# A change to a kernel

A Trainium2 kernel in raw Bass. Each change is traced through the code before it is run; then its result is given, and at the end why.

## The inputs

From the reference program:

~~~python
kernel_name = 'mk_flamingo_gated_d2_seqx_r4_2cfd16'
~~~

The reference program's inputs, by name, type and shape:

~~~text
x: float32 [4, 512, 512]
ctx_1024: float32 [4, 512, 256]
g_xattn: float32 [2]
g_ffn: float32 [2]
L0_xattn_Wq: float32 [128, 256]
L0_xattn_bq: float32 [128]
L0_xattn_Wk: float32 [128, 256]
L0_xattn_bk: float32 [128]
L0_ffn_Wg: float32 [8, 512, 512]
L0_ffn_Wu: float32 [8, 512, 512]
L0_ffn_Wd: float32 [8, 512, 512]
L0_ffn_Ga: float32 [2, 512, 64]
L0_ffn_Gb: float32 [2, 64, 512]
L0_ffn_Ua: float32 [2, 512, 64]
L0_ffn_Ub: float32 [2, 64, 512]
L0_ffn_Da: float32 [2, 512, 64]
L0_ffn_Db: float32 [2, 64, 512]
L0_ffn_Wr: float32 [512, 8]
L0_ffn_temperature: float32 [1]
L1_xattn_Wq: float32 [512, 512]
L1_xattn_bq: float32 [512]
L1_xattn_Wk: float32 [256, 512]
L1_xattn_bk: float32 [512]
L1_xattn_Wv: float32 [256, 512]
L1_xattn_bv: float32 [512]
L1_xattn_Wkv_dca: float32 [256, 1024]
L1_xattn_bkv_dca: float32 [1024]
L1_xattn_qn_w: float32 [32]
L1_xattn_qn_b: float32 [32]
L1_xattn_kn_w: float32 [32]
L1_xattn_kn_b: float32 [32]
L1_xattn_kn_dca_w: float32 [32]
L1_xattn_kn_dca_b: float32 [32]
L1_xattn_Wo: float32 [512, 512]
L1_xattn_bo: float32 [512]
L1_ffn_rms_weight: float32 [512]
L1_ffn_router_w: float32 [512, 8]
L1_ffn_w_gate: float32 [8, 512, 256]
L1_ffn_w_up: float32 [8, 512, 256]
L1_ffn_w_down: float32 [8, 256, 512]
L1_ffn_sw_gate: float32 [512, 256]
L1_ffn_sw_up: float32 [512, 256]
L1_ffn_sw_down: float32 [256, 512]
~~~

## The kernel

This version passes the check below. Parts that the changes do not touch are left out, as marked.

~~~python
import concourse.bass as bass
from concourse import mybir
from contextlib import ExitStack
LOWER = 0.5 - 0.28768207245178085
CENTER = 0.36787944117144233
class Queue:
    def __init__(self, name):
        self.name, self.items, self.count = name, [], 0
    def op(self, fn, *waits, inc=True):
        self.items.append((fn, waits, (self.name, 1) if inc else None))
        self.count += inc
        return (self.name, self.count)
    def replay(self, eng, sems):
        seen = {}
        for fn, waits, inc in self.items:
            for name, value in waits:
                if value > seen.get(name, 0):
                    eng.wait_ge(sems[name], value)
                    seen[name] = value
            ins = fn(eng) if fn else None
            if inc:
                ins.then_inc(sems[inc[0]], inc[1])
class Turns:
    def __init__(self, places):
        self.places, self.at, self.free, self.held = places, 0, [()] * len(places), [False] * len(places)
    def take(self):
        i = next(j % len(self.places) for j in range(self.at, self.at + len(self.places))
                 if not self.held[j % len(self.places)])
        self.at = i + 1
        self.held[i] = True
        return i, self.places[i], self.free[i]
    def release(self, i, *tokens):
        self.free[i], self.held[i] = tokens, False
def flamingo(nc, a, out):
    f32, f32r = mybir.dt.float32, mybir.dt.float32r
    ALU, ACT, X_ = mybir.AluOpType, mybir.ActivationFunctionType, mybir.AxisListType.X
    P = 128
    SCALE = 32.0 ** -0.5
    pe, act, dve, pool, sp = (Queue(n) for n in ("pe", "act", "dve", "pool", "sp"))
    streams = {}
    def dma(dst, src, stream, *waits):
        sp.items.append((lambda e: e.dma_start(dst, src), waits, (stream, 16)))
        streams[stream] = streams.get(stream, 0) + 16
        return (stream, streams[stream])
    keep = ExitStack()
    def tensors(stack):
        return lambda name, shape, dt=f32: stack.enter_context(nc.sbuf_tensor(name, shape, dt))
    sb = tensors(keep)
    PS = keep.enter_context(nc.psum_tensor("PS", [P, 8, 512], f32))
    X = sb("X", [P, 16, 512])
    ident = sb("ident", [P, P])
    TG = sb("TG", [P, 4])
    graw = sb("graw", [P, 4])
    tinv = sb("tinv", [P, 2])
    RANK = sb("RANK", [P, 8])
    mhalf = sb("mhalf", [P, 64])
    WT = sb("WT", [P, 16, 8])
    st = sb("st", [P, 16, 6])
    mv = sb("mv", [P, 16, 2])
    vv = sb("vv", [P, 64])
    yy = sb("yy", [P, 64])
    tt_ = sb("tt_", [P, 64])
    rw, rs = [], []
    def barrier():
        for q in (pe, act, dve, pool, sp):
            q.items.append((None, tuple((o.name, o.count) for o in (pe, act, dve, pool) if o is not q), None))
    dma(graw[:, :], a["g"], "ld_c")
    cl = dma(tinv[:, 0:1], a["temp"], "ld_c")
    t = pool.op(lambda e: e.memset(ident[:, :], 0.0))
    t_id = pool.op(lambda e: e.affine_select(out=ident[:, :], in_=ident[:, :], compare_op=ALU.not_equal, fill=1.0,
                                             base=0, pattern=[[-1, P]], channel_multiplier=1), t)
    t_mh = pool.op(lambda e: e.memset(mhalf[:, :], -0.5))
    for i in range(8):
        t_rank = dve.op(lambda e, i=i: e.memset(RANK[:, i:i + 1], 8.0 - i))
    t_tg = act.op(lambda e: e.activation(TG[:, :], graw[:, :], ACT.Tanh), cl)
    t_ti = dve.op(lambda e: e.reciprocal(tinv[:, 1:2], tinv[:, 0:1]), cl)
    dve.items.append((None, (t_tg,), None))
    factors = Turns(list(range(4)))
    def rsqrt(var, eps, n, *waits, q=pool):
        i, _, free = factors.take()
        v, y, w = (x[:, 16 * i:16 * i + n] for x in (vv, yy, tt_))
        t = q.op(lambda e: e.tensor_scalar(v, var, eps, None, ALU.add), *waits)
        t = q.op(lambda e: e.tensor_tensor(y, v, mhalf[:, 0:n], ALU.pow), t, *free)
        t = q.op(lambda e: e.tensor_tensor(w, y, y, ALU.mult), t)
        t = q.op(lambda e: e.tensor_tensor(w, w, v, ALU.mult), t)
        t = q.op(lambda e: e.tensor_scalar(w, w, -0.5, 1.5, ALU.mult, ALU.add), t)
        return i, y, q.op(lambda e: e.tensor_tensor(y, y, w, ALU.mult), t)
    def rsqrt_of(src, scale, eps, n, q, t):
        i, _, free = factors.take()
        v, y, w = (x[:, 16 * i:16 * i + n] for x in (vv, yy, tt_))
        t = dve.op(lambda e: e.tensor_scalar(v, src, scale, eps, ALU.mult, ALU.add), t, *free)
        t = pool.op(lambda e: e.tensor_tensor(y, v, mhalf[:, 0:n], ALU.pow), t)
        if q is dve:
            for _ in range(2):
                yield
        t = q.op(lambda e: e.tensor_tensor(w, y, y, ALU.mult), t)
        t = q.op(lambda e: e.tensor_tensor(w, w, v, ALU.mult), t)
        t = q.op(lambda e: e.tensor_scalar(w, w, -0.5, 1.5, ALU.mult, ALU.add), t)
        return i, y, q.op(lambda e: e.tensor_tensor(y, y, w, ALU.mult), t)
    def row_stats(ts, *waits):
        for i in ts:
            s = dve.op(lambda e, i=i: e.bn_stats(st[:, i, :], X[:, i, :]), *waits)
        for i in ts:
            s = dve.op(lambda e, i=i: e.bn_aggr(mv[:, i, :], st[:, i, :]), s)
        return s
    def transpose4(src, banks, *waits):
        i, bank, free = banks.take()
        def fn(e):
            for c in range(4):
                last = e.transpose(PS[:, bank, c * P:(c + 1) * P], src(c), ident[:, :])
            return last
        return i, bank, pe.op(fn, *waits, *free)
    def mm3(e, out_, a_, b_, start, stop):
        e.matmul(out_, a_[0], b_[0], start=start, stop=False)
        e.matmul(out_, a_[0], b_[1], start=False, stop=False)
        return e.matmul(out_, a_[1], b_[0], start=False, stop=stop)
    def both(pair, *index):
        return tuple(x[index] for x in pair)
    def pair_of(sb, name, shape):
        return tuple(sb(name + h, shape, f32r) for h in "hl")
    ALL = slice(None)
    def split(dst, src, q, *waits):
        th = act.op(lambda e: e.activation(dst[0], src, ACT.Copy), *waits)
        return th, q.op(lambda e: e.tensor_tensor(dst[1], src, dst[0].bitcast(f32), ALU.subtract), th)
    def row_tools(sb, tag, NW, wide):
        WK_ = [sb(f"wrk{tag}{i}", [P, 512]) for i in range(NW)]
        gsum = [sb(f"gsum{tag}{i}", [P, 4, 16]) for i in range(4)]
        rows, stats = Turns(WK_), Turns(gsum)
        def head_norm(src, t, dst, *free, wide=wide):
            s3 = src[:, :].rearrange("p (h d) -> p h d", d=32)
            gi, gs, gfree = stats.take()
            def b32(v):
                return v.unsqueeze(2).to_broadcast([P, 16, 32])
            t = dve.op(lambda e: e.tensor_reduce(gs[:, 0, :], s3, axis=X_, op=ALU.add), t, *gfree)
            t = dve.op(lambda e: e.tensor_scalar(gs[:, 1, :], gs[:, 0, :], 1.0 / 32, None, ALU.mult), t)
            t = wide.op(lambda e: e.tensor_tensor(s3, s3, b32(gs[:, 1, :]), ALU.subtract), t)
            yield
            if wide is pool:
                yield
            i, sq, fr = rows.take()
# ... lines 141 to 144 left out
            rows.release(i, t)
            iq, y, t = yield from rsqrt_of(gs[:, 2, :], 1.0 / 32, 1e-6, 16, wide, t)
            if wide is pool:
                yield
            t = wide.op(lambda e: e.tensor_tensor(dst.rearrange("p (h d) -> p h d", d=32), s3, b32(y), ALU.mult),
                       t, *free)
            stats.release(gi, t)
            factors.release(iq, t)
            return t
        return rows, head_norm
    def rounds(*gens):
        gens = list(gens)
        while gens:
            gens = [g for g in gens if next(g, "done") != "done"]
    Kd = nc.dram_tensor("Kd", (4, 4, 2, P, 512), f32, kind="Internal").ap()
    Vd = nc.dram_tensor("Vd", (4, 512, 512), f32, kind="Internal").ap()
# ... lines 161 to 163 left out
    sb = tensors(ph)
    wqT, wkT = pair_of(sb, "wqT", [P, 2, P]), pair_of(sb, "wkT", [P, 2, P])
    bqk = sb("bqk", [P, 2])
    CT = [sb("CTa", [P, 2, 512])] * 2
    qT = [pair_of(sb, "qTa", [P, 512])] * 2
    kT = [pair_of(sb, "kTa", [P, 512])] * 2
    CY = [pair_of(sb, f"CY{i}", [P, 2, 768]) for i in range(2)]
    AT = [sb(f"ATa{i}", [P, 4, 512]) for i in range(2)]
    ATT = pair_of(sb, "ATTa", [P, 4, 512])
    XN = [sb(f"XNa{i}", [P, 512]) for i in range(2)]
    XT = pair_of(sb, "XTa", [P, 4, 512])
# ... lines 175 to 179 left out
    def load_ct(b):
        for c in range(2):
            ct_loaded[b] = dma(CT[0][:, c, :], a["ctxT"][b, c * P:(c + 1) * P, :], "ld_ct", *used_ct[0])
    def split_ct(b):
        s_ = b % 2
        for lo, to, n in ((0, 0, 512), (384, 512, 112), (496, 752, 16)):
            th, tl = split(both(CY[s_], ALL, ALL, slice(to, to + n)), CT[0][:, :, lo:lo + n], dve, ct_loaded[b],
                           *cy_used[s_], *cy_free[s_], *t_zero)
        used_ct[0] = (tl,)
        cy_ready[b] = (th, tl)
        if b < 3:
            load_ct(b + 1)
# ... lines 192 to 210 left out
    for c in CY:
        for x in c:
            t_zero.append(pool.op(lambda e, x=x: e.memset(x[:, :, 624:752].bitcast(f32), 0.0)))
    split_ct(0)
    w_free = []
# ... lines 216 to 219 left out
    def stats():
        for g in range(4):
            for i in range(4 * g, 4 * g + 4):
                t = row_stats([i], xl[i | 3])
                if i % 2:
                    yield
            sl = slice(4 * g, 4 * g + 4)
            i, y, r = rsqrt(mv[:, sl, 1], 1e-5, 4, t, t_mh)
            r = pool.op(lambda e, y=y, sl=sl: e.tensor_scalar(rstd0[:, sl], y, 1.0, None, ALU.mult), r)
            factors.release(i, r)
            r = pool.op(lambda e, sl=sl: e.tensor_tensor(nmr[:, sl], mv[:, sl, 0], rstd0[:, sl], ALU.mult), r)
            first[g] = pool.op(lambda e, sl=sl: e.tensor_scalar(nmr[:, sl], nmr[:, sl], -1.0, None, ALU.mult), r)
            yield
    def l0_front(b):
        s_, made = b % 2, []
        for j, (w, dst) in enumerate(((wqT, qT[s_]), (wkT, kT[s_]))):
            i, bank, free = banks.take()
            def fn(e, w=w, bank=bank):
                for c in range(2):
                    last = mm3(e, PS[:, bank, :], both(w, ALL, c), both(CY[s_], ALL, c, slice(0, 512)), c == 0, c == 1)
                return last
            made.append((i, bank, pe.op(fn, *w_split, *cy_ready[b], *free)))
# ... lines 242 to 253 left out
        for m in range(6):
# ... lines 255 to 260 left out
            if 1 <= m < 5:
# ... lines 262 to 264 left out
                t = dve.op(lambda e, k=k, bank=bank: e.tensor_reduce(
                    mx[:, 0, k:k + 1], PS[:, bank, :], axis=X_, op=ALU.max), t)
                t = dve.op(lambda e, k=k: e.tensor_scalar(mx[:, 1, k:k + 1], mx[:, 0, k:k + 1], -1.0, None, ALU.mult), t)
                done[n] = act.op(lambda e, k=k, n=n, bank=bank: e.activation(
                    AT[s_][:, n, :], PS[:, bank, :], ACT.Exp, bias=mx[:, 1, k:k + 1],
                    accum_out=sm[:, 0, k:k + 1]), t, *used_at[s_])
                banks.release(i, done[n])
            if m < 4:
                i, bank, free = banks.take()
                got[m] = i, bank, pe.op(lambda e, n=m, bank=bank: mm3(
                    e, PS[:, bank, :], both(qT[s_], ALL, slice(n * P, (n + 1) * P)), both(kT[s_], ALL), True, True),
                    th, tl, *free)
                used_qk[0] = (got[m][2],)
            yield
        l0_tok[b] = at
    def l0_back(b):
        s_ = b % 2
        tats, txt = [], []
        def normal(n):
            k = b * 4 + n
            return act.op(lambda e, k=k, n=n: e.activation(
                XN[n % 2][:, :], X[:, k, :], ACT.Identity, bias=nmr[:, k:k + 1], scale=rstd0[:, k:k + 1]),
                first[b], *xn_free[n % 2])
        def row(n, xn):
            i, bank, t = transpose4(lambda c: XN[n % 2][:, c * P:(c + 1) * P], banks, xn, t_id)
            xn_free[n % 2] = (t,)
            def drain():
                txt.extend(split(both(XT, ALL, ALL, slice(n * P, (n + 1) * P)),
                                 PS[:, bank, :].rearrange("p (c t) -> p c t", c=4), dve, t, *att_free[0]))
                banks.release(i, *txt[-2:])
            return drain
        def weights(c):
            i, bank, t = transpose4(lambda n: AT[s_][:, n, c * P:(c + 1) * P], banks, l0_tok[b])
            used_at[s_] = (t,)
            def drain():
                tats.extend(split(both(ATT, ALL, c), PS[:, bank, :], dve, t, *att_free[0]))
                banks.release(i, *tats[-2:])
            return drain
# ... lines 303 to 311 left out
            drain()
        while b not in l0_tok:
            yield
        for c in range(4):
            drain = weights(c)
            yield
            drain()
        yield
        for n in range(4):
            k = b * 4 + n
            i, bank, free = banks.take()
            for h in range(2):
                def fn(e, h=h, n=n, bank=bank):
                    for c in (2 * h, 2 * h + 1):
                        last = mm3(e, PS[:, bank, :], both(XT, ALL, c, slice(n * P, (n + 1) * P)),
                                   both(ATT, ALL, c), c == 0, c == 3)
                    return last
                t = pe.op(fn, *txt, *tats, *free)
                if n == 3 and h:
                    att_free[0] = (t,)
                yield
            x_ = dve.op(lambda e, k=k, bank=bank: e.scalar_tensor_tensor(
                X[:, k, :], PS[:, bank, :], TG[:, 0:1], X[:, k, :], ALU.mult, ALU.add), t, t_tg)
            banks.release(i, x_)
    KN = [sb("KN", [P, 4, 512])] * 2
    VO = [sb(f"VO{i}", [P, 512]) for i in range(2)]
    KH = [sb(f"KH{i}", [P, 512], f32r) for i in range(2)]
    KL = [sb(f"KL{i}", [P, 512], f32r) for i in range(2)]
    rows, head_norm = row_tools(sb, "a", 7, dve)
    Kb = Turns([6, 7])
    kn_free, vo_free, kh_free = [()], [(), ()], [(), ()]
    def keys_values(b):
        s_ = b % 2
        def key_tile(n):
            i, bank, free = Kb.take()
            t = project_tile(n, WK, WKd, bank, free)
            wi, wk, fr = rows.take()
            bias = bk3 if n == 3 else bk
            yield
            t = dve.op(lambda e: e.tensor_tensor(wk[:, :], PS[:, bank, :], bias[:, :], ALU.add), t, wl1, *fr)
            Kb.release(i, t)
            kn_t[n] = yield from head_norm(wk, t, KN[s_][:, n, :], *kn_free[0])
            rows.release(wi, kn_t[n])
        def value_tile(n):
            i, bank, free = Kb.take()
            t = project_tile(n, WV, WVd, bank, free)
            vo, bias = VO[n % 2], bv3 if n == 3 else bv
            yield
            t = dve.op(lambda e: e.tensor_tensor(vo[:, :], PS[:, bank, :], bias[:, :], ALU.add), t, wl1, *vo_free[n % 2])
            Kb.release(i, t)
            vo_free[n % 2] = (dma(Vd[b, n * P:(n + 1) * P, :], vo[:, :], f"st_v{n % 2}", t),)
            yield
        def project_tile(n, w, wd, bank, free):
            prods = [(w, n * P if n < 3 else 512, c) for c in range(2)]
            if n == 3:
                prods += [(wd, 640, c) for c in range(2)]
            def fn(e):
                for j, (w_, o, c) in enumerate(prods):
                    last = mm3(e, PS[:, bank, :], both(CY[s_], ALL, c, slice(o, o + P)), both(w_, ALL, c),
                               j == 0, j == len(prods) - 1)
                return last
            t = pe.op(fn, *w_free, *cy_ready[b], *free)
            cy_free[s_] = (t,)
            return t
        def key_group(g):
# ... lines 377 to 387 left out
            yield
            tl = pool.op(lambda e: e.tensor_tensor(
                kl[:, :], wk[:, :], kh[:, :].bitcast(f32), ALU.subtract), th, *kh_free[g % 2])
            rows.release(wi, tl)
            dma(Kd[b, g, 0], kh[:, :].bitcast(f32), f"st_k{g % 2}", th)
            kh_free[g % 2] = (dma(Kd[b, g, 1], kl[:, :].bitcast(f32), f"st_k{g % 2}", tl),)
            yield
        kn_t = [None] * 4
        for tile in (key_tile, value_tile):
            for n in range(4):
                active.append(tile(n))
                yield
        kv_done.append(b)
        while None in kn_t:
            yield
        for g in range(4):
# ... lines 404 to 406 left out
    def l0_all():
        for b in range(4):
            gens = [l0_back(b)] + ([l0_front(0)] if b == 0 else [])
            if b < 3:
                while b - 1 not in kv_done and b >= 1:
                    gens[:] = [g for g in gens if next(g, "done") != "done"]
                    yield
# ... lines 414 to 421 left out
    def kv_all():
        for b in range(4):
            while b not in cy_ready:
                yield
            for _ in keys_values(b):
                active[:] = [x for x in active if next(x, "done") != "done"]
                yield
        while active:
            active[:] = [x for x in active if next(x, "done") != "done"]
            yield
# ... lines 432 to 435 left out
    def router_top2(sc, mask, k, m_, *waits):
        sh = [P, 16, 8]
        def bc(v):
            return v[:, :].unsqueeze(2).to_broadcast(sh)
        rk = RANK[:, :].unsqueeze(1).to_broadcast(sh)
        t = waits
        for r in range(2):
            t = dve.op(lambda e: e.tensor_reduce(m_[:, :], sc[:, :, :], axis=X_, op=ALU.max), *t)
            t = dve.op(lambda e: e.tensor_tensor(k[:, :, :], sc[:, :, :], bc(m_), ALU.is_equal), t)
            t = dve.op(lambda e: e.tensor_tensor(k[:, :, :], k[:, :, :], rk, ALU.mult), t, t_rank)
            t = dve.op(lambda e: e.tensor_reduce(m_[:, :], k[:, :, :], axis=X_, op=ALU.max), t)
            t = dve.op(lambda e: e.tensor_tensor(k[:, :, :], k[:, :, :], bc(m_), ALU.is_equal), t)
            if r == 0:
                t = dve.op(lambda e: e.tensor_copy(mask[:, :, :], k[:, :, :]), t)
                t = (dve.op(lambda e: e.scalar_tensor_tensor(
                    sc[:, :, :], k[:, :, :], -10.0, sc[:, :, :], ALU.mult, ALU.add), t),)
            else:
                t = dve.op(lambda e: e.tensor_tensor(mask[:, :, :], mask[:, :, :], k[:, :, :], ALU.add), t)
        return t
    def moe(L, F, experts, n_router, weigh, scaled, lora):
        ph = ExitStack()
        sb = tensors(ph)
        NF = F // P
        rw[:] = [sb(f"rw{L}{i}", [P, 16, 8]) for i in range(6)]
        rs[:] = [sb(f"rs{L}{i}", [P, 16]) for i in range(4)]
        SCL, OFF = (sb(f"{n}{L}", [P, 16]) for n in ("SCL", "OFF"))
        HH = sb(f"HH{L}", [P, 4, 2048], f32r)
        HL = sb(f"HL{L}", [P, 4, 2048], f32r)
        W = {"g": [sb(f"Wg{L}{h}", [P, 4, F], f32r) for h in "hl"],
             "u": [sb(f"Wu{L}{h}", [P, 4, F], f32r) for h in "hl"],
             "d": [sb(f"Wd{L}{h}", [P, NF, 512], f32r) for h in "hl"]}
        STG = [sb(f"STG{L}{i}", [P, 4 * F]) for i in range(2)]
        SG = sb(f"SG{L}", [P, NF, 512])
        MT = [sb(f"MT{L}{i}", [P, 512]) for i in range(2)]
        MH = sb(f"MH{L}", [P, NF, 512], f32r)
        ML = sb(f"ML{L}", [P, NF, 512], f32r)
        RB = sb(f"RB{L}", [P, 4, 16], f32r)
        LG = sb(f"LG{L}", [P, 16, 8])
        RR = sb(f"RR{L}", [P, 4, 8])
        if scaled:
            rmsw = sb(f"rmsw{L}", [P, 4])
            rl = dma(rmsw[:, :], a["rmsw"], f"ld_r{L}")
        if lora:
            LA = sb(f"LA{L}", [64, 512])
            LB = sb(f"LB{L}", [64, 512])
        banks = Turns(list(range(8)))
        rl = dma(RR[:, :, :], a[f"router{L}"].rearrange("(c p) e -> p c e", p=P), f"ld_r{L}")
        slot_free = {"g": (), "u": (), "d": ()}
        ready = {}
        stage_free = [(), ()]
        lora_free = [()]
        nst = [0]
        def prep(e_, which):
            if e_ >= len(experts):
                return
            s_ = nst[0] % 2
            nst[0] += 1
            stg = STG[s_]
            src = experts[e_][which]
            cols = F if which in "gu" else 512
            t = dma(stg[:, :].rearrange("p (c f) -> p c f", f=cols), src.rearrange("(c p) f -> p c f", p=P),
                    f"ld_s{L}{s_}", *stage_free[s_])
            if lora and e_ < 2:
                dma(LA[:, :], a[f"lora_{which}a"][e_], f"ld_l{L}", *lora_free[0])
                tl = dma(LB[:, :], a[f"lora_{which}b"][e_], f"ld_l{L}", *lora_free[0])
                for c in range(4):
                    i, bank, free = banks.take()
                    tm = pe.op(lambda e, c=c, bank=bank: e.matmul(
                        PS[:, bank, :], LA[:, c * P:(c + 1) * P], LB[:, :], start=True, stop=True), tl, *free)
                    td = dve.op(lambda e, c=c, bank=bank, stg=stg: e.tensor_tensor(
                        stg[:, c * 512:(c + 1) * 512], PS[:, bank, :], stg[:, c * 512:(c + 1) * 512], ALU.add), tm, t)
                    banks.release(i, td)
                lora_free[0] = (tm,)
                t = td
            wh, wl_ = (w[:, :, :].rearrange("p c f -> p (c f)") for w in W[which])
            th = act.op(lambda e: e.activation(wh, stg[:, :], ACT.Copy), t, *slot_free[which])
            tl = dve.op(lambda e: e.tensor_tensor(wl_, stg[:, :], wh.bitcast(f32), ALU.subtract), th, *slot_free[which])
            stage_free[s_] = (tl,)
            ready[e_, which] = (th, tl)
        factor_ready = {}
        def factor_group(g):
            sl = slice(4 * g, 4 * g + 4)
            s = row_stats(range(4 * g, 4 * g + 4))
            iq, y, r = rsqrt(mv[:, sl, 1], 1e-5, 4, s)
            if scaled:
                r = pool.op(lambda e: e.tensor_tensor(OFF[:, sl], y, y, ALU.mult), r)
                r = pool.op(lambda e: e.tensor_tensor(OFF[:, sl], OFF[:, sl], mv[:, sl, 1], ALU.mult), r)
                iq2, y2, r = rsqrt(OFF[:, sl], 1e-6, 4, r)
                r = pool.op(lambda e: e.tensor_tensor(SCL[:, sl], y, y2, ALU.mult), r)
                factors.release(iq2, r)
            else:
                r = pool.op(lambda e: e.tensor_scalar(SCL[:, sl], y, 1.0, None, ALU.mult), r)
            factors.release(iq, r)
            r = pool.op(lambda e: e.tensor_tensor(OFF[:, sl], mv[:, sl, 0], SCL[:, sl], ALU.mult), r)
            factor_ready[g] = pool.op(lambda e: e.tensor_scalar(OFF[:, sl], OFF[:, sl], -1.0, None, ALU.mult), r)
        def to_parts(k, i, bank, t):
            if scaled:
                for c in range(4):
                    th = act.op(lambda e, c=c: e.activation(
                        HH[:, c, k * P:(k + 1) * P], PS[:, bank, c * P:(c + 1) * P], ACT.Copy,
                        scale=rmsw[:, c:c + 1]), t, rl)
                for c in range(4):
                    tl = dve.op(lambda e, c=c: e.scalar_tensor_tensor(
                        HL[:, c, k * P:(k + 1) * P], PS[:, bank, c * P:(c + 1) * P], rmsw[:, c:c + 1],
                        HH[:, c, k * P:(k + 1) * P].bitcast(f32), ALU.mult, ALU.subtract), th)
            else:
                th, tl = split(both((HH, HL), ALL, ALL, slice(k * P, (k + 1) * P)),
                               PS[:, bank, :].rearrange("p (c t) -> p c t", c=4), dve, t)
            banks.release(i, th, tl)
            hr[k // 4] = (th, tl)
        sg_free, mt_free = [()] * NF, [(), ()]
        m_free = [()] * NF
        nmt = [0]
        sg_t, m_t = {}, {}
        def gate(e_, j):
            wh, wl_ = W["g"]
            for f in range(NF):
                i, bank, free = banks.take()
                def fn(e, f=f, bank=bank):
                    for c in range(4):
                        rh_, rl_ = (h[:, c, j * 512:(j + 1) * 512] for h in (HH, HL))
                        fs = slice(f * P, (f + 1) * P)
                        e.matmul(PS[:, bank, :], wh[:, c, fs], rh_, start=c == 0, stop=False)
                        e.matmul(PS[:, bank, :], wh[:, c, fs], rl_, start=False, stop=False)
                        last = e.matmul(PS[:, bank, :], wl_[:, c, fs], rh_, start=False, stop=c == 3)
                    return last
                t = t_pe = pe.op(fn, *ready[e_, "g"], *hr[j], *free)
                yield
                t = act.op(lambda e, f=f, bank=bank: e.activation(SG[:, f, :], PS[:, bank, :], ACT.Silu),
                           t, *sg_free[f])
                sg_t[f] = t
                banks.release(i, t)
                if f == NF - 1:
                    slot_free["g"] = (t_pe,)
        def up(e_, j):
            wh, wl_ = W["u"]
            for f in range(NF):
                i, bank, free = banks.take()
                def fn(e, f=f, bank=bank):
                    for c in range(4):
                        rh_, rl_ = (h[:, c, j * 512:(j + 1) * 512] for h in (HH, HL))
                        fs = slice(f * P, (f + 1) * P)
                        e.matmul(PS[:, bank, :], wh[:, c, fs], rh_, start=c == 0, stop=False)
                        e.matmul(PS[:, bank, :], wh[:, c, fs], rl_, start=False, stop=False)
                        last = e.matmul(PS[:, bank, :], wl_[:, c, fs], rh_, start=False, stop=c == 3)
                    return last
                t = t_pe = pe.op(fn, *ready[e_, "u"], *free)
                yield
                n = nmt[0] % 2
                nmt[0] += 1
                tm = dve.op(lambda e, f=f, n=n, bank=bank: e.tensor_tensor(
                    MT[n][:, :], PS[:, bank, :], SG[:, f, :], ALU.mult), t, sg_t[f], *mt_free[n])
                banks.release(i, tm)
                sg_free[f] = (tm,)
                th = act.op(lambda e, f=f, n=n: e.activation(MH[:, f, :], MT[n][:, :], ACT.Copy), tm, *m_free[f])
                tl = pool.op(lambda e, f=f, n=n: e.tensor_tensor(
                    ML[:, f, :], MT[n][:, :], MH[:, f, :].bitcast(f32), ALU.subtract), th, *m_free[f])
                mt_free[n] = (tl,)
                m_t[f] = (th, tl)
                if f == NF - 1:
                    slot_free["u"] = (t_pe,)
        def down(e_, j, final):
            wh, wl_ = W["d"]
            for q in range(4):
                i, bank, free = banks.take()
                def fn(e, q=q, bank=bank):
                    for f in range(NF):
                        mh, ml = (m[:, f, q * P:(q + 1) * P] for m in (MH, ML))
                        e.matmul(PS[:, bank, :], mh, wh[:, f, :], start=f == 0, stop=False)
                        e.matmul(PS[:, bank, :], mh, wl_[:, f, :], start=False, stop=False)
                        last = e.matmul(PS[:, bank, :], ml, wh[:, f, :], start=False, stop=f == NF - 1)
                    return last
                waits = [w for f in range(NF) for w in m_t[f]]
                t = pe.op(fn, *ready[e_, "d"], *waits, *free)
                k = 4 * j + q
                w = WT[:, k, e_:e_ + 1] if e_ < n_router else TG[:, 3:4]
                tx = dve.op(lambda e, k=k, w=w, bank=bank: e.scalar_tensor_tensor(
                    X[:, k, :], PS[:, bank, :], w, X[:, k, :], ALU.mult, ALU.add), t, twt)
                banks.release(i, tx)
                if final:
                    dma(out[k * P:(k + 1) * P, :], X[:, k, :], "st_out", tx)
            for f in range(NF):
                m_free[f] = (t,)
            slot_free["d"] = (t,)
        hr = {}
        turned = None
        gens = [gate(0, 0), up(0, 0)]
        factor_group(0)
        for k in range(17):
            if k in (2, 6, 10):
                factor_group((k + 2) // 4)
            last = turned
            if k < 16:
                n = nmt[0] % 2
                nmt[0] += 1
                xn = act.op(lambda e, k=k, n=n: e.activation(
                    MT[n][:, :], X[:, k, :], ACT.Identity, bias=OFF[:, k:k + 1], scale=SCL[:, k:k + 1]),
                    factor_ready[k // 4], *mt_free[n])
                i, bank, t = transpose4(lambda c, n=n: MT[n][:, c * P:(c + 1) * P], banks, xn)
                mt_free[n] = (t,)
                turned = k, i, bank, t
            if last:
                to_parts(*last)
            if k == 1:
                rh = act.op(lambda e: e.activation(RB[:, :, 0:8], RR[:, :, :], ACT.Copy), rl)
                rlo = dve.op(lambda e: e.tensor_tensor(
                    RB[:, :, 8:16], RR[:, :, :], RB[:, :, 0:8].bitcast(f32), ALU.subtract), rh)
            if k in (1, 3):
                prep(0, "gu"[k // 2])
            if k > 4:
                while gens and next(gens[0], "done") == "done":
                    gens.pop(0)
        while gens:
            if next(gens[0], "done") == "done":
                gens.pop(0)
        prep(0, "d")
        i, rbank, rfree = banks.take()
        for j in range(4):
            i2, bank, free = banks.take()
            js = slice(j * 512, (j + 1) * 512)
            def fn(e, bank=bank, js=js):
                for c in range(4):
                    e.matmul(PS[0:16, bank, :], RB[:, c, :], HH[:, c, js], start=c == 0, stop=False)
                    last = e.matmul(PS[0:8, bank, :], RB[:, c, 0:8], HL[:, c, js], start=False, stop=c == 3)
                return last
            t = pe.op(fn, *hr[j], rh, rlo, *free)
            n = nmt[0] % 2
            nmt[0] += 1
            t = act.op(lambda e, n=n, bank=bank: e.activation(MT[n][0:16, :], PS[0:16, bank, :], ACT.Copy),
                       t, *mt_free[n])
            banks.release(i2, t)
            def fn(e, j=j, n=n):
                for c in range(4):
                    o = (4 * j + c) * 16
                    last = e.transpose(PS[:, rbank, o:o + 16], MT[n][0:16, c * P:(c + 1) * P], ident[0:16, 0:16])
                return last
            t = pe.op(fn, t, *rfree)
            mt_free[n] = (t,)
        lg = PS[:, rbank, 0:256].rearrange("p (k e) -> p k e", e=16)
        t2 = dve.op(lambda e: e.tensor_copy(LG[:, :, :], lg[:, :, 8:16]), t)
        t2 = dve.op(lambda e: e.tensor_tensor(LG[:, :, :], lg[:, :, 0:8], LG[:, :, :], ALU.add), t2)
        banks.release(i, t2)
        twt, _ = weigh(LG[:, :, :], t2)
        def all_of(gen):
            for _ in gen:
                pass
        steps = [(e_, j) for e_ in range(len(experts)) for j in range(4)]
        for n, (e_, j) in enumerate(steps):
            nxt = steps[n + 1] if n + 1 < len(steps) else None
            if nxt:
                all_of(gate(*nxt))
                if nxt[1] == 3:
                    prep(nxt[0] + 1, "g")
            down(e_, j, L == 1 and e_ == len(experts) - 1)
            if j == 3:
                prep(e_ + 1, "d")
            if nxt:
                all_of(up(*nxt))
                if nxt[1] == 3:
                    prep(nxt[0] + 1, "u")
        barrier()
        ph.close()
    def bc8(v):
        return v[:, :].unsqueeze(2).to_broadcast([P, 16, 8])
    def weigh0(lg, t):
        z, s_, w, fb, k, mask = rw
        a_, b_, c_, d_ = rs
        t = tf = dve.op(lambda e: e.tensor_scalar(z[:, :, :], lg, tinv[:, 1:2], None, ALU.mult), t, t_ti)
        t = act.op(lambda e: e.activation(s_[:, :, :], z[:, :, :], ACT.Tanh, scale=0.5), t)
        t = dve.op(lambda e: e.tensor_scalar(s_[:, :, :], s_[:, :, :], 1.0, 0.5, ALU.add, ALU.mult), t)
        t1 = dve.op(lambda e: e.tensor_scalar(z[:, :, :], s_[:, :, :], LOWER, None, ALU.is_ge), t)
        t2 = dve.op(lambda e: e.tensor_scalar(mask[:, :, :], s_[:, :, :], 0.5, None, ALU.is_le), t)
        t3 = dve.op(lambda e: e.tensor_scalar(k[:, :, :], s_[:, :, :], CENTER, None, ALU.subtract), t)
        t3 = dve.op(lambda e: e.scalar_tensor_tensor(
            k[:, :, :], k[:, :, :], -1.0, k[:, :, :], ALU.mult, ALU.max), t3)
# ... lines 711 to 714 left out
        t = dve.op(lambda e: e.tensor_reduce(a_[:, :], w[:, :, :], axis=X_, op=ALU.add), t)
        tn = dve.op(lambda e: e.tensor_scalar(b_[:, :], a_[:, :], 1e-8, None, ALU.is_lt), t)
        t = dve.op(lambda e: e.tensor_copy(s_[:, :, :], fb[:, :, :]), tb)
        t = router_top2(fb, mask, k, c_, t)
        t = dve.op(lambda e: e.tensor_tensor(s_[:, :, :], s_[:, :, :], mask[:, :, :], ALU.mult), t)
        t = dve.op(lambda e: e.tensor_reduce(c_[:, :], s_[:, :, :], axis=X_, op=ALU.add), t)
        t = dve.op(lambda e: e.tensor_scalar(c_[:, :], c_[:, :], 1e-8, None, ALU.max), t)
        t = dve.op(lambda e: e.reciprocal(c_[:, :], c_[:, :]), t)
        t = dve.op(lambda e: e.tensor_tensor(c_[:, :], c_[:, :], b_[:, :], ALU.mult), t, tn)
# ... lines 724 to 727 left out
        t = dve.op(lambda e: e.tensor_reduce(c_[:, :], w[:, :, :], axis=X_, op=ALU.add), t)
        t = dve.op(lambda e: e.tensor_scalar(c_[:, :], c_[:, :], 1e-8, None, ALU.max), t)
        t = dve.op(lambda e: e.reciprocal(c_[:, :], c_[:, :]), t)
        t = dve.op(lambda e: e.tensor_scalar(c_[:, :], c_[:, :], TG[:, 2:3], None, ALU.mult), t)
        return dve.op(lambda e: e.tensor_tensor(WT[:, :, :], w[:, :, :], bc8(c_), ALU.mult), t), tf
    def weigh1(lg, t):
# ... lines 734 to 746 left out
        t = dve.op(lambda e: e.reciprocal(c_[:, :], c_[:, :]), t)
        t = dve.op(lambda e: e.tensor_scalar(c_[:, :], c_[:, :], TG[:, 3:4], None, ALU.mult), t)
        return dve.op(lambda e: e.tensor_tensor(WT[:, :, :], w[:, :, :], bc8(c_), ALU.mult), t), tf
    moe(0, 512, [{"g": a["Wg0"][e_], "u": a["Wu0"][e_], "d": a["Wd0"][e_]} for e_ in range(8)],
        8, weigh0, False, True)
    ph = ExitStack()
    sb = tensors(ph)
    NPB = 3
    Wq, Wo = pair_of(sb, "Wq1", [P, 4, 512]), pair_of(sb, "Wo1", [P, 4, 512])
    bq, bt = (sb(f"{n}1", [P, 512]) for n in ("bq", "bt"))
    XS = pair_of(sb, "XS1", [P, 4, 512])
    QN = [sb(f"QN1{i}", [P, 4, 512]) for i in range(2)]
    V = [sb(f"V1{i}", [P, 4, 512]) for i in range(2)]
    TH = [sb("TH", [P, 512], f32r)]
    TL = [sb("TL", [P, 512], f32r)]
    QS = [sb(f"QS{i}", [96, 4, 512], f32r) for i in range(2)]
    KS = [sb(f"KS{i}", [96, 4, 512], f32r) for i in range(2)]
    Pt = [sb(f"Pt{i}", [P, 2, 512]) for i in range(NPB)]
    PT = [sb(f"PT{i}", [P, 2, 512]) for i in range(2)]
    CX = pair_of(sb, "CX1", [P, 4, 512])
    mxs = sb("mxs", [P, 4, 2, 4])
    ssum = sb("ssum", [P, 4, 6])
    RS = [sb(f"RS1{i}", [P, 4, 2, 4]) for i in range(2)]
    rows, head_norm = row_tools(sb, "b", 7, pool)
    w2_raw = ((V[1], Wq, "Wq1"), (QN[1], Wo, "Wo1"))
    w2_loaded = [dma(raw[:, :, :], a[name].rearrange("(c p) f -> p c f", p=P), "ld_w2" + name)
# ... lines 773 to 775 left out
    def split_w2(j):
        w2[j] = split(both(w2_raw[j][1], ALL, ALL, ALL), w2_raw[j][0][:, :, :], dve, w2_loaded[j])
# ... lines 778 to 787 left out
    def xrows(b):
        for k in range(4 * b, 4 * b + 4):
            s = row_stats([k])
            yield
        iq, y, r = rsqrt(mv[:, 4 * b:4 * b + 4, 1], 1e-5, 4, s)
        yield
        yield
# ... lines 795 to 797 left out
        for n in range(5):
            if n < 4:
                if n:
                    wi, wk, fr = rows.take()
                xn = dve.op(lambda e, n=n, wk=wk: e.tensor_scalar(
                    wk[:, :], X[:, 4 * b + n, :], mv[:, 4 * b + n, 0:1], y[:, n:n + 1], ALU.subtract, ALU.mult), r, *fr)
                now = wi, wk, xn
            if n:
                i, bank, t = transpose4(lambda c, wk=last[1]: wk[:, c * P:(c + 1) * P], Mb, last[2])
                rows.release(last[0], t)
                def drain(n=n - 1, i=i, bank=bank, t=t):
                    ts = split(both(XS, ALL, ALL, slice(n * P, (n + 1) * P)),
                               PS[:, bank, :].rearrange("p (c t) -> p c t", c=4), dve, t, *free_of["xt"])
                    xs_t.extend(ts)
                    Mb.release(i, *ts)
                drains.append(drain)
            last = now
            yield "stop"
        factors.release(iq, xn)
        tok["xs", b], tok["read", b] = xs_t, xn
    def queries(b):
        tok["v", b] = dma(V[b % 2][:, :, :], Vd[b].rearrange("(n p) f -> p n f", p=P), f"ld_v{b % 2}",
                          *kv_stored, *v_free[b % 2])
        for n in range(4):
            i, bank, free = Mb.take()
            for c in range(4):
                t = pe.op(lambda e, n=n, c=c, bank=bank: mm3(
                    e, PS[:, bank, :], both(XS, ALL, c, slice(n * P, (n + 1) * P)), both(Wq, ALL, c), c == 0, c == 3),
                    *tok["xs", b], *w2[0], *free)
                if c < 3:
                    yield
            free_of["xt"] = (t,)
            def drain(n=n, i=i, bank=bank, t=t):
                wi, wk, fr = rows.take()
                td = dve.op(lambda e: e.tensor_tensor(wk[:, :], PS[:, bank, :], bq[:, :], ALU.add), t, wl2, *fr)
                Mb.release(i, td)
                norms.append(norm_tile(b, n, wi, wk, td))
            drains.append(drain)
            yield "stop"
    def norm_tile(b, n, wi, wk, td):
        td = yield from head_norm(wk, td, QN[b % 2][:, n, :], *free_of[f"qn{b % 2}"],
                                  wide=pool if b else dve)
        rows.release(wi, td)
        tok["qn", b] = td
        if n == 3:
            tok["full", b] = True
    def stacks(b, g):
        s_ = g % 2
        for p, part in enumerate((0, 0, 1)):
            tk = dma(KS[s_][32 * p:32 * p + 32, :, :].bitcast(f32),
                     Kd[b, g, part].rearrange("(h r) t -> r h t", r=32), f"ks{s_}", *kv_stored, *stack_free[s_])
        i, bank, t = transpose4(lambda n: QN[b % 2][:, n, g * P:(g + 1) * P], Tb, tok["qn", b])
        if g == 3:
            free_of[f"qn{b % 2}"] = (t,)
        wi, wk, fr = rows.take()
        ty = act.op(lambda e: e.activation(
            wk[:, :], PS[:, bank, :], ACT.Identity, bias=lnp[:, 1:2], scale=lnp[:, 0:1]), t, t_lnp, *fr)
        Tb.release(i, ty)
        TH_, TL_ = TH[0], TL[0]
        yield
        th = act.op(lambda e: e.activation(TH_[:, :], wk[:, :], ACT.Copy), ty, *free_of["th"])
        yield
        tl = pool.op(lambda e: e.tensor_tensor(
            TL_[:, :], wk[:, :], TH_[:, :].bitcast(f32), ALU.subtract), th, *free_of["th"])
        rows.release(wi, tl)
        for p, part, t in ((0, TH_, th), (2, TH_, th), (1, TL_, tl)):
            for hl in range(4):
                td = dma(QS[s_][32 * p:32 * p + 32, hl, :].bitcast(f32), part[32 * hl:32 * hl + 32, :].bitcast(f32),
                         f"qs{s_}", t, *stack_free[s_])
        free_of["th"] = (td,)
        tok["stack", b, g] = (tk, td)
        yield
    fast, slow, tails, factor_rows = [], [], [], []
    units = [(b, g, q, pr) for b in range(4) for g in range(4) for q in range(4) for pr in range(2)]
    def scores(n):
# ... lines 873 to 875 left out
        def fn(e):
            for j in range(2):
                last = e.matmul(PS[:, bk_[j], :], QS[s_][:, 2 * pr + j, q * P:(q + 1) * P],
                                KS[s_][:, 2 * pr + j, :], start=True, stop=True)
            return last
# ... lines 881 to 886 left out
        t1 = dve.op(lambda e: e.tensor_reduce(mxs[:, m, 0, 2:4], PS[:, b0:b0 + 2, 496:512], axis=X_, op=ALU.max), t)
        t1 = dve.op(lambda e: e.tensor_scalar(mxs[:, m, 1, :], mxs[:, m, 0, :], -SCALE, None, ALU.mult), t1)
        tok["max", n] = (t1, i, b0, old)
    def exponentials(n):
        m, pb = n % 4, Pt[n % NPB]
        t1, i, b0, old = tok["max", n]
        for j in range(2):
            act.op(lambda e, j=j: e.activation(
                pb[:, j, 0:496], PS[:, b0 + j, 0:496], ACT.Exp, bias=mxs[:, m, 1, j:j + 1], scale=SCALE,
                accum_out=ssum[:, m, j:j + 1]), t1, *p_free[n % NPB], *old)
            te = act.op(lambda e, j=j: e.activation(
                pb[:, j, 496:512], PS[:, b0 + j, 496:512], ACT.Exp, bias=mxs[:, m, 1, 2 + j:3 + j], scale=SCALE,
                accum_out=ssum[:, m, 2 + j:3 + j]), t1)
        Sb.release(i, te)
        tok["exp", n] = te
# ... lines 902 to 928 left out
    def turn(n):
        pb, pt = Pt[n % NPB], PT[n % 2]
        for j in range(2):
            i, bank, t = transpose4(lambda c, j=j: pb[:, j, c * P:(c + 1) * P], Tb, *tok["p", n])
            if j == 0:
                t_ = act.op(lambda e, j=j, bank=bank: e.activation(pt[:, j, :], PS[:, bank, :], ACT.Copy),
                            t, *pt_free[n % 2])
            else:
                t_ = dve.op(lambda e, j=j, bank=bank: e.tensor_copy(pt[:, j, :], PS[:, bank, :]),
                            t, *pt_free[n % 2])
# ... lines 939 to 947 left out
        def fn(e):
            for c in range(4):
                for j in range(2):
                    h = 2 * pr + j
                    last = e.matmul(PS[32 * h:32 * h + 32, bank, q * P:(q + 1) * P],
                                    V[b % 2][:, c, (4 * g + h) * 32:(4 * g + h) * 32 + 32],
                                    pt[:, j, c * P:(c + 1) * P], start=c == 0, stop=c == 3,
                                    tile_position=(0, 32 * h))
            return last
# ... lines 957 to 965 left out
    def mixed(b, g, wi, wk, t):
        while b and ("projected", b - 1) not in tok:
            yield
        ts = split(both(CX, ALL, g), wk[:, :], pool, t, *free_of["cx"])
        rows.release(wi, *ts)
        tok["cxt", b] = ts
    def project(b, ring=Mb):
        for n in range(4):
            tb = pool.op(lambda e, k=4 * b + n: e.tensor_tensor(X[:, k, :], X[:, k, :], bt[:, :], ALU.add),
                         tok["read", b], t_bt)
            i, bank, free = ring.take()
            for c in range(4):
                t = pe.op(lambda e, n=n, c=c, bank=bank: mm3(
                    e, PS[:, bank, :], both(CX, ALL, c, slice(n * P, (n + 1) * P)), both(Wo, ALL, c), c == 0, c == 3),
                    *tok["cxt", b], *w2[1], *free)
                if c < 3:
                    yield
            if n == 3:
                free_of["cx"] = (t,)
            def drain(n=n, k=4 * b + n, i=i, bank=bank, t=t, tb=tb):
                if n == 3:
                    tok["projected", b] = True
                t_ = dve.op(lambda e: e.scalar_tensor_tensor(
                    X[:, k, :], PS[:, bank, :], TG[:, 1:2], X[:, k, :], ALU.mult, ALU.add), t, tb)
                ring.release(i, t_)
            drains.append(drain)
            yield "stop"
    def drain_all():
        while drains:
            drains.pop(0)()
    def run(gen):
        for y in gen:
            drain_all()
            if y == "stop":
                norms[:] = [x for x in norms if next(x, "done") != "done"]
# ... lines 1001 to 1008 left out
    free_of["qn1"] = w2[1]
    t_bt = dve.op(lambda e: e.tensor_scalar(bt[:, :], bt[:, :], TG[:, 1:2], None, ALU.mult), wl2)
    rounds(stacks(0, 0))
    slow.append(xrows(1))
    def advance(gens, times=1):
        for _ in range(times):
            while gens:
                y = next(gens[0], "done")
                if y == "stop":
                    return
                if y != "done":
                    break
                gens.pop(0)
    def finish(gens):
        while gens:
            drain_all()
            advance(gens)
        drain_all()
    scores(0)
    for n in range(len(units) + 3):
        m = n % 32
        if n < len(units):
            b, g, q, pr = units[n]
            exponentials(n)
        if 1 <= n <= len(units):
            small(n - 1)
        if n + 1 < len(units):
            scores(n + 1)
        drain_all()
        if 2 <= n <= len(units) + 1:
            turn(n - 2)
        if n >= 3:
            mix(n - 3)
        if n < len(units):
            if m % 8 == 0 and g < 3:
                fast.append(stacks(b, g + 1))
            if m == 4 and b:
                slow.append(project(b - 1))
            if m == (4 if b else 0) and b < 3:
                slow.append(queries(b + 1))
                if b < 2:
                    slow.append(xrows(b + 2))
            if m == 25 and b < 3:
                while ("full", b + 1) not in tok:
                    drain_all()
                    advance(slow)
                    norms[:] = [x for x in norms if next(x, "done") != "done"]
                fast.append(stacks(b + 1, 0))
            advance(factor_rows)
            norms[:] = [x for x in norms if next(x, "done") != "done"]
            advance(fast)
            advance(slow, 2 if m >= 4 or not b else 1)
            advance(tails)
        else:
            advance(factor_rows)
    slow.append(project(3, Tb))
    finish(fast)
    finish(tails)
    finish(slow)
    barrier()
    ph.close()
    experts = [{"g": a["Wg1"][e_], "u": a["Wu1"][e_], "d": a["Wd1"][e_]} for e_ in range(8)]
    experts.append({"g": a["sg"], "u": a["su"], "d": a["sd"]})
    moe(1, 256, experts, 8, weigh1, True, False)
    sems = {n: keep.enter_context(nc.semaphore("s_" + n)) for n in ("pe", "act", "dve", "pool", *streams)}
    with keep:
        block = keep.enter_context(nc.Block())
        @block.sync
        def _(eng):
            sp.replay(eng, sems)
            eng.wait_ge(sems["st_out"], streams["st_out"])
        @block.tensor
        def _(eng):
            pe.replay(eng, sems)
        @block.scalar
        def _(eng):
            act.replay(eng, sems)
        @block.vector
        def _(eng):
            dve.replay(eng, sems)
        @block.gpsimd
        def _(eng):
            pool.replay(eng, sems)
def kernel(**inputs):
    import numpy as np
# ... lines 1094 to 1096 left out
    def rows(x, n=128):
        return np.broadcast_to(x.reshape(1, -1), (n, x.size))
    def per_head(x):
        return np.stack([x[..., 0:32], x[..., 32:64]])
# ... lines 1101 to 1130 left out
    arrays = {"in_" + n: np.ascontiguousarray(x) for n, x in arrays.items()}
    nc = bacc.Bacc("TRN2", target_bir_lowering=False, num_devices=1)
    aps = {n[3:]: nc.dram_tensor(n, x.shape, mybir.dt.from_np(x.dtype), kind="ExternalInput").ap()
           for n, x in arrays.items()}
    out = nc.dram_tensor("out_0", (2048, 512), mybir.dt.float32, kind="ExternalOutput").ap()
# ... lines 1136 to 1139 left out
~~~

## The check

Each version is built for the chip and then run in the instruction-level simulator with its race detector on. The run must end, and the outputs must be finite and agree with the reference within bounds. A version can fail by a data race, a semaphore race, a deadlock, NaN or inf, wrong values, a read of memory that it has not written, or a refusal by the build. The simulator fills memory that was never written with NaN and refuses most reads of bytes that still belong to an earlier tile. The race detector takes semaphore waits and drains, with what follows from them, as order. Queue order serves between TensorE's matmuls and transposes, except in the row-tile case below; on another engine it does not order a compute instruction's write after an earlier compute instruction's read, whatever the distance. It also counts as data races, when nothing orders them, two engines on one PSUM bank and 32-partition quadrant, reads included; two matmuls from different row tiles of one tiling mode into one bank and quadrant; and two Pool instructions in which different Q7 cores both read or both write the same 16 partitions, the cores being counted from each operand's start partition. A wait on an engine's compute instruction covers its earlier compute instructions. Most reads of SBUF or PSUM bytes last written under another tensor's name are refused, padding included.

## Change 1, to the kernel above

~~~diff
--- before.py
+++ after.py
@@ -103,6 +103,25 @@
         for i in ts:
             s = dve.op(lambda e, i=i: e.bn_aggr(mv[:, i, :], st[:, i, :]), s)
         return s
+    SCL, OFF = (sb(n, [P, 16]) for n in ("SCL", "OFF"))
+    factor_ready = {}
+    def factor_group(g, scaled):
+        sl = slice(4 * g, 4 * g + 4)
+        if g in factor_ready:
+            return
+        s = row_stats(range(4 * g, 4 * g + 4), ("dve", dve.count))
+        iq, y, r = rsqrt(mv[:, sl, 1], 1e-5, 4, s)
+        if scaled:
+            r = pool.op(lambda e: e.tensor_tensor(OFF[:, sl], y, y, ALU.mult), r)
+            r = pool.op(lambda e: e.tensor_tensor(OFF[:, sl], OFF[:, sl], mv[:, sl, 1], ALU.mult), r)
+            iq2, y2, r = rsqrt(OFF[:, sl], 1e-6, 4, r)
+            r = pool.op(lambda e: e.tensor_tensor(SCL[:, sl], y, y2, ALU.mult), r)
+            factors.release(iq2, r)
+        else:
+            r = pool.op(lambda e: e.tensor_scalar(SCL[:, sl], y, 1.0, None, ALU.mult), r)
+        factors.release(iq, r)
+        r = pool.op(lambda e: e.tensor_tensor(OFF[:, sl], mv[:, sl, 0], SCL[:, sl], ALU.mult), r)
+        factor_ready[g] = pool.op(lambda e: e.tensor_scalar(OFF[:, sl], OFF[:, sl], -1.0, None, ALU.mult), r)
     def transpose4(src, banks, *waits):
         i, bank, free = banks.take()
         def fn(e):
@@ -333,6 +352,9 @@
             x_ = dve.op(lambda e, k=k, bank=bank: e.scalar_tensor_tensor(
                 X[:, k, :], PS[:, bank, :], TG[:, 0:1], X[:, k, :], ALU.mult, ALU.add), t, t_tg)
             banks.release(i, x_)
+        yield
+        if b < 3:
+            factor_group(b, False)
     KN = [sb("KN", [P, 4, 512])] * 2
     VO = [sb(f"VO{i}", [P, 512]) for i in range(2)]
     KH = [sb(f"KH{i}", [P, 512], f32r) for i in range(2)]
@@ -458,7 +480,6 @@
         NF = F // P
         rw[:] = [sb(f"rw{L}{i}", [P, 16, 8]) for i in range(6)]
         rs[:] = [sb(f"rs{L}{i}", [P, 16]) for i in range(4)]
-        SCL, OFF = (sb(f"{n}{L}", [P, 16]) for n in ("SCL", "OFF"))
         HH = sb(f"HH{L}", [P, 4, 2048], f32r)
         HL = sb(f"HL{L}", [P, 4, 2048], f32r)
         W = {"g": [sb(f"Wg{L}{h}", [P, 4, F], f32r) for h in "hl"],
@@ -512,22 +533,6 @@
             tl = dve.op(lambda e: e.tensor_tensor(wl_, stg[:, :], wh.bitcast(f32), ALU.subtract), th, *slot_free[which])
             stage_free[s_] = (tl,)
             ready[e_, which] = (th, tl)
-        factor_ready = {}
-        def factor_group(g):
-            sl = slice(4 * g, 4 * g + 4)
-            s = row_stats(range(4 * g, 4 * g + 4))
-            iq, y, r = rsqrt(mv[:, sl, 1], 1e-5, 4, s)
-            if scaled:
-                r = pool.op(lambda e: e.tensor_tensor(OFF[:, sl], y, y, ALU.mult), r)
-                r = pool.op(lambda e: e.tensor_tensor(OFF[:, sl], OFF[:, sl], mv[:, sl, 1], ALU.mult), r)
-                iq2, y2, r = rsqrt(OFF[:, sl], 1e-6, 4, r)
-                r = pool.op(lambda e: e.tensor_tensor(SCL[:, sl], y, y2, ALU.mult), r)
-                factors.release(iq2, r)
-            else:
-                r = pool.op(lambda e: e.tensor_scalar(SCL[:, sl], y, 1.0, None, ALU.mult), r)
-            factors.release(iq, r)
-            r = pool.op(lambda e: e.tensor_tensor(OFF[:, sl], mv[:, sl, 0], SCL[:, sl], ALU.mult), r)
-            factor_ready[g] = pool.op(lambda e: e.tensor_scalar(OFF[:, sl], OFF[:, sl], -1.0, None, ALU.mult), r)
         def to_parts(k, i, bank, t):
             if scaled:
                 for c in range(4):
@@ -620,10 +625,10 @@
         hr = {}
         turned = None
         gens = [gate(0, 0), up(0, 0)]
-        factor_group(0)
+        factor_group(0, scaled)
         for k in range(17):
             if k in (2, 6, 10):
-                factor_group((k + 2) // 4)
+                factor_group((k + 2) // 4, scaled)
             last = turned
             if k < 16:
                 n = nmt[0] % 2
@@ -679,6 +684,7 @@
         def all_of(gen):
             for _ in gen:
                 pass
+        factor_ready.clear()
         steps = [(e_, j) for e_ in range(len(experts)) for j in range(4)]
         for n, (e_, j) in enumerate(steps):
             nxt = steps[n + 1] if n + 1 < len(steps) else None
@@ -1044,6 +1050,8 @@
                 fast.append(stacks(b, g + 1))
             if m == 4 and b:
                 slow.append(project(b - 1))
+            if b == 3 and m in (20, 24, 28):
+                factor_group(m // 4 - 5, True)
             if m == (4 if b else 0) and b < 3:
                 slow.append(queries(b + 1))
                 if b < 2:
~~~

### Trace

1. The hunks in order.
 - Hunk 1: `SCL`, `OFF` ([P,16] f32, 64 bytes each) come from the `keep` stack. `factor_ready` and `factor_group(g, scaled)` become common to the kernel, gain an early return, and `row_stats` gains the wait `("dve", dve.count)`. Touches X, st, mv, vv, yy, tt_, `factors`.
 - Hunk 2: `l0_back(b)` ends with a `yield` and, for b < 3, `factor_group(b, False)`.
 - Hunk 3: the per-layer `SCL`, `OFF` go.
 - Hunk 4: the local `factor_group` and its dict go.
 - Hunk 5: the calls in `moe` pass `scaled`.
 - Hunk 6: `factor_ready.clear()` before the expert steps.
 - Hunk 7: at b = 3, m = 20, 24, 28, `factor_group(0/1/2, True)`.

2. Names and scope. At hunk 1 `sb` is still `tensors(keep)`, so both tensors precede every phase stack. `moe` no longer assigns SCL or OFF, so its lambdas resolve to the outer ones. Each call of `factor_group` has its own `sl`, `y`, `y2`, none rebound before replay. `factors` and `rsqrt` are defined earlier in the function. This closes.

3. Space. `moe` is unchanged in total. Attention phase 1, in bytes per partition:
 - Keep: X 32768, ident 512, TG and graw 32, tinv 8, RANK 32, mhalf 256, WT 512, st 384, mv 128, vv/yy/tt_ 768, sum 35400.
 - Phase: Wq/Wo pairs 32768, bq/bt 4096, XS 16384, QN 16384, V 16384, TH/TL 4096, QS 16384, KS 16384, Pt 12288, PT 8192, CX 16384, mxs/ssum/RS 480, work rows 14336, gsum 1024, sum 175584.
 - Together 210984, and with the new 128 bytes 211112. The Trainium skill, on the SBUF page, gives about 208 KiB usable, leaving about 1,700. The lines left out use at least a small `lnp`, and any further tensor there is not printed. A growth of 128 bytes needs an almost exactly full phase to fail. The layer 0 phase cannot be fully summed, and its growth is the same 128 bytes.

4. First trip, b = 0 in layer 0. The last instructions of `l0_back` are `x_ = dve.op(... X[:, k, :] ...)` for k = 0..3, all recorded before the added call. Does bn_stats see the written X? `row_stats(range(0, 4), ("dve", dve.count))` waits on the count that includes all four. Then `bn_aggr` waits on the last bn_stats, and a wait covers earlier instructions. RAW is closed by the explicit wait, which is needed because the vector engine page says a same-engine read after write is not made safe by the pipeline drain.

5. WAR on mv and st. `stats()` has Pool read `mv[:, sl, 1]` and `mv[:, sl, 0]`; can the new bn_aggr overwrite them first? `first[b]` is the last Pool op of that group. `normal` on ScalarE waits for it, the transposes wait for `xn`, the splits wait for the transposes, the products wait for `*txt`, and `x_` waits for the products. The new dve wait follows `x_`. So the Pool reads precede the write. st is touched by VectorE alone, behind the same wait.

6. Scratch slots. `rsqrt` writes `v` with only `*waits`, not `*free`. Could VectorE still be reading `v` from a key tile's `rsqrt_of` (q is dve)? That slot must have been released before `take()`, so its VectorE reads are recorded before `s`; the first Pool op waits on `s`, which covers them. The earlier Pool read of `v` by `pow` is waited for by the VectorE multiply, also before `s`. The reverse direction: a later `rsqrt_of` on this slot has VectorE write `v` under `*free`, which is the Pool token of the SCL copy, behind every Pool read of v, w and y. Closed both ways.

7. Slot exhaustion. `factors` has four places. A key tile takes one, yields twice, and releases in its third step; tiles start one per step, so step s+1 holds two and step s+2 frees one as it takes another. Two held plus one for `factor_group` makes three. Within four.

8. `mhalf` is read by Pool without `t_mh` in the call. `stats()` passed `t_mh` for group 0 before `first[0]` existed, so the Pool queue has already waited on it. All later Pool instructions follow that wait.

9. Into `moe(0)`. `factor_group(0)` returns early; k = 2 and 6 ask for groups 1 and 2, also early returns; k = 10 asks for group 3, which is computed there. The normalising activation waits `factor_ready[k // 4]`, a Pool token covering both SCL and OFF writes. Does anything change X rows 0..11 between the early statistics and this use? In the printed code the only X update in that phase is `x_`. The next is `down`, recorded after the k loop. If the unprinted driver in `l0_all` stopped a generator early, the key would be absent and `moe` would compute it.

10. Staleness across layers. `factor_ready.clear()` is recorded in `moe(0)` after the k loop used all four groups and before `down` changes X. At b = 3, m = 20 the dict is empty, so groups 0, 1, 2 are computed anew with scaled True. `moe(1)` then returns early on them and computes group 3. No stale layer 0 factor survives.

11. Is X final at m = 20, 24, 28 of b = 3? Rows 0..3 are updated by `project(0)` during b = 1, rows 4..7 by `project(1)` in b = 2. Group 2 needs `project(2)`, appended at m = 4 of b = 3. `queries(3)` is exhausted or at its end, because the m = 25 loop of b = 2 required `("full", 3)`. `advance(slow, 2)` gives two yields per unit; a tile has three plain yields and a "stop", so two units per tile: m = 4-5, 6-7, 8-9, 10-11. The last drain falls at m = 12. By m = 28 all four updates are recorded, with 16 units of slack. The Pool bias add is ordered before them through `tb`.

12. Order in phase 1. VectorE reads of mv by `xn` precede `dve.count`; Pool's read in xrows is waited for through `r` by `xn`. ScalarE reads of SCL and OFF in `moe(0)` lie before its `barrier()`, so Pool may overwrite. In the scaled branch, `OFF = y*y`, its product, the second rsqrt and the final OFF write each wait on `r`, so Pool's write after read is chained. The new operands are all SBUF, with no PSUM operand on Pool.

13. The scaled branch holds two slots. xrows(3) and the norm tiles were completed before b = 3, since `("full", 3)` comes from the last of them and xrows(3) precedes queries(3). What `factor_rows` holds is in lines left out; the printed lines show no other holder then.

14. Deadlock. The added waits name only counts already recorded, so no cycle can form; VectorE waits on its own past. The semaphore increments stay one per recorded `op`.

15. Forecast. No fault is found. The riskiest new access is the read of X rows 8..11 at m = 28, closed by `project(2)` draining at m = 12 together with the wait `("dve", dve.count)`. Residual doubt lies in the unprinted tensors of phase 1 and in `factor_rows`. The version is expected to pass.

Verdict before the run: it passes the check (chance of passing: 90 in 100).

### Result

The version passed the check.

## Why change 1 passed

A near version failed with a data race:

~~~text
RaceCondition: Single-core race (core 0)
READ(X) without proper synchronization with prior op WRITE(X) which is DVE instruction #189, but this READ is only synchronized with DVE instructions through #186.
Prior Instruction I-16675 : DVE TensorScalarPtr wait:S[s_pe]>=48 out=[dt.float32@X_set+1536:[[8192, 128], [1, 512]]] in=[dt.float32@PS_set+2560:[[4096, 128], [1, 512]], dt.float32@TG_set:[[4, 128], [1, 1]], dt.float32@X_set+1536:[[8192, 128], [1, 512]]] op0=AluOpType.mult reverse0=False op1=AluOpType.add reverse1=False apply_transpose=False is_tensor_scalar_addr=False is_scalar_tensor_tensor=True is_tensor_tensor_scan=False negate_second_output=False  update:S[s_dve]++1
[cut]
~~~

From that version to this one:

~~~diff
--- before.py
+++ after.py
@@ -110,5 +110,5 @@
         if g in factor_ready:
             return
-        s = row_stats(range(4 * g, 4 * g + 4))
+        s = row_stats(range(4 * g, 4 * g + 4), ("dve", dve.count))
         iq, y, r = rsqrt(mv[:, sl, 1], 1e-5, 4, s)
         if scaled:
~~~

The easiest place to break was the new call after the last `x_` in `l0_back`. `row_stats` now reads X rows that VectorE has just updated. In the change, `s = row_stats(range(4 * g, 4 * g + 4), ("dve", dve.count))` makes the first bn_stats wait for every VectorE instruction recorded so far, all four `x_` included.

The near version differs only by lacking that argument. Its message names the write: `X_set+1536` is row 3 (3 × 512), a scalar_tensor_tensor out of bank 5 (2560 / 512), VectorE #189. The read was synchronized only through #186. The reader is likely the bn_stats of row 3 in `factor_group(0, False)`, since the message does not name it.

The deciding rule comes from the message and the vector engine page: VectorE queue order does not make a write visible to a later VectorE read. The old wait-less call stood inside `moe`. Before `moe(1)`, rows 0..3 were last written by `project(0)` during b = 1, and VectorE has since waited for TensorE products that waited for those writes; what precedes `moe(0)` is in lines left out.

The other risks close too: Pool's reads of mv end before `first[b]`, on which the chain to `x_` depends; `factor_ready.clear()` drops layer 0 factors; and `project(2)` has drained by m = 12, before the call at m = 28. Chip behaviour was not run.

The trace in hindsight. The forecast was right. Step 4 decided it: it named the four `x_` writes, the wait on `dve.count`, and the rule that the drain does not protect a same-engine read after write. The near version's race is that pair with the wait removed. The recount agrees: 210984 + 128 = 211112 bytes, about 1,700 below the usable space of about 208 KiB; project(2) takes two units per tile and drains at m = 12, 16 units before 28. Step 3 rested on the unprinted rest of the phase, step 9 on the unprinted `l0_all` driver, and step 13 on what `factor_rows` holds. The pass settles, for the simulator, that the space suffices and that four factor slots are enough.

To carry over. When statistics are moved from behind a barrier to just after the VectorE instructions that write their input, check that a wait or an explicit drain orders the first read after those writes, because VectorE queue order does not cover the read after write.
